# A change to a kernel

A Trainium2 kernel in raw Bass. Each change is traced through the code before it is run; then its result is given, and at the end why.

## The kernel

This version passes the check below. Parts that the changes do not touch are left out, as marked.

~~~python
from contextlib import ExitStack
import numpy as np
import concourse.bass as bass
from concourse import mybir
F32 = mybir.dt.float32
F32R = mybir.dt.float32r
I32 = mybir.dt.int32
U32 = mybir.dt.uint32
ACT = mybir.ActivationFunctionType
ALU = mybir.AluOpType
AX = mybir.AxisListType
P = 128
ITEMS, ITEM_T, D = 64, 32, 512
TOKENS = ITEMS * ITEM_T
C = D // P
N_COND = 8
GROUPS, N_LORA, RANK0 = 8, 16, 32
BI = 4
BT = BI * ITEM_T
NBLK = (ITEMS + N_COND * (BI - 1)) // BI
SLOTS = NBLK * BI
# ... lines 22 to 25 left out
GT = GI * ITEM_T
RANKS = (8, 16, 32, 64)
RMAX = RANKS[-1]
# ... lines 29 to 34 stand in the diff
SUB = TB // P
UNROLL = 4
RING = 4
AHEAD = RING
GPB = TB * GROUPS // TOKENS
R2 = GPB * RANK0
# ... lines 41 to 47 stand in the diff
CONST_AT = {}
_at = 0
for _k, _w in CONST_W.items():
# ... lines 51 to 54 left out
def constants():
    c = np.zeros((P, CONST_N), np.float32)
    def put(name, a):
        a = np.asarray(a, np.float32)
        a = a.reshape(a.shape[0], -1)
        c[:a.shape[0], CONST_AT[name]:CONST_AT[name] + a.shape[1]] = a
    p = np.arange(P)[:, None]
    put("ident", np.eye(P))
    put("item_mask", 0.5 * (p // RANK1 == np.arange(GT)[None] // ITEM_T))
    put("group_mask", p % R2 // RANK0 == np.arange(TB)[None] // (TOKENS // GROUPS))
    put("delta", p % RANK0 == np.arange(RANK0)[None])
    put("ones", np.ones((P, P)))
# ... lines 67 to 72 stand in the diff
    put("slot_no", np.broadcast_to(np.arange(SLOTS), (P, SLOTS)))
    put("dummy", np.broadcast_to(ITEMS + np.arange(SLOTS), (P, SLOTS)))
    put("quadrant", p // ITEM_T == np.arange(BI)[None])
    put("row_in_item", p % ITEM_T)
    put("chunk_row", np.broadcast_to(np.append(np.arange(NF) * N_ADP * RANK1, 0), (P, NF + 1)))
    put("rank_row", p % RANK1)
    return c
def two_layers(nc, a, out):
    with ExitStack() as ctx:
        base = -(-nc.sbuf_base // 64) * 64
        top = {"at": base}
        def sb(name, shape, dt, at=None):
            size = 4 * int(np.prod(shape[1:]))
            if at is None:
                at = top["at"]
                top["at"] = at + -(-size // 32) * 32
            return nc.alloc_sbuf_tensor_at(name, list(shape), dt, offset=at)
# ... lines 90 to 96 left out
        bias = sb("bias", [P, 2 * C + 1], F32)
        k_at = top["at"]
        k_hi, k_lo = pair("kern", [P, C, D])
# ... lines 100 to 109 stand in the diff
        rb_at = top["at"]
        rb_raw = sb("rb_raw", [RMAX, D], F32)
        rb_lo = sb("rb_lo", [RMAX, D], F32R, at=rb_at)
        idx_tab = sb("idx_tab", [P, ITEMS // GI, NF + 1], U32)
        idx_blk = sb("idx_blk", [P, NGT, NF + 1], U32)
        idx_row = sb("idx_row", [P, 2, NGT], U32)
        shared_from = top["at"]
        w_hi = sb("cond_w_hi", [P, N_COND, C * D], F32R)
        w_at = top["at"]
        w_raw = sb("cond_w_raw", [P, N_COND, C * D], F32)
        w_lo = sb("cond_w_lo", [P, N_COND, C * D], F32R, at=w_at)
        xs_at = top["at"]
        xs = sb("xs", [P, RING, D], F32)
        xt_at = top["at"]
        xs_hi, xs_lo = pair("xs_t", [P, AHEAD, D])
        h0_at = top["at"]
# ... lines 126 to 144 stand in the diff
        ids0 = sb("ids0", [ITEMS, 1], I32)
        ids0f = sb("ids0f", [ITEMS, 1], F32)
        ids1 = sb("ids1", [P, GROUPS], I32)
        ids1f = sb("ids1f", [P, GROUPS], F32)
# ... lines 149 to 155 stand in the diff
        over = sb("over", [ITEMS, N_COND, ITEMS // BI], F32)
        nblk = sb("nblk", [ITEMS, N_COND], F32)
        earlier = sb("earlier_n", [ITEMS, N_COND, N_COND], F32)
        start = sb("start", [ITEMS, N_COND], F32)
        place = sb("place", [ITEMS, N_COND], F32)
        own = sb("own", [ITEMS, N_COND], F32)
        slot = sb("slot", [ITEMS, 1], F32)
        perm = sb("perm", [ITEMS, SLOTS], F32)
        item_g = sb("item_g", [P, SLOTS], F32)
        empty = sb("empty", [P, SLOTS], F32)
        dummy = sb("dummy_s", [P, SLOTS], F32)
        item_s = sb("item_s", [P, SLOTS], F32)
        sel_g = sb("sel_g", [P, NBLK, BI], F32)
# ... lines 169 to 174 stand in the diff
        wf_hi = sb("wf_hi", [P, C, D], F32R)
        ra_hi = sb("ra_hi", [P, C, RS], F32R)
        rb_hi = sb("rb_hi", [RMAX, D], F32R)
        tok_at = top["at"]
# ... lines 179 to 182 left out
        x1_lo_at = top["at"]
        x1_lo = sb("x1_lo", [P, C, TB], F32R)
        x1_sum = sb("x1_sum", [P, C, TB], F32, at=x1_lo_at)
        ae_hi, ae_lo = pair("ae", [P, C, 2 * R2])
# ... lines 187 to 190 left out
        tm_at = top["at"]
        tm = sb("tm", [P, TB], F32)
        tg_at = top["at"]
        tg_hi, tg_lo = pair("tg", [P, 2, TB])
        be_at = top["at"]
        td_hi, td_lo = pair("td", [P, TB])
# ... lines 197 to 202 stand in the diff
        ab = sb("ab", [P, 2, NGT, STAB], F32)
        bu_hi, bu_lo = pair("bu", [P, 2, NGT, 2 * P])
        ad_hi, ad_lo = pair("ad", [P, 2, NGT * P])
        scores_at = top["at"]
        silu = sb("silu", [P, TB], F32)
        r64_at = top["at"]
# ... lines 209 to 211 left out
        r64 = sb("r64", [2 * R2, TB], F32, at=r64_at)
        soft = sb("soft", [P, 12, SUB, NR], F32)
        mexp = sb("mexp", [P, SUB, RMAX], F32, at=tm_at)
# ... lines 215 to 220 stand in the diff
        psU = psum("psU", [P, TB])
        psX = psum("psX", [P, TB])
        H0_BANK = (psX, psT, psG, psU)
        A_BANK = (psT, psG, psT, psX)
# ... lines 225 to 235 stand in the diff
            idx_b fix_in at_ps at_hi_s at_lo_s tg_ps tg_m tg_hi_s tg_lo_s bd_hi_s bd_lo_s
            idx_r gu_in dn_in ab_in0 ab_in1 gu_hi_s gu_lo_s bu_hi_s bu_lo_s dn_hi_s dn_lo_s
            ad_ps ad_hi_s ad_lo_s gate_ps up_ps silu_s act_f_s act_hi_s act_lo_s td_ps dn_ps
            td_m td_hi_s td_lo_s h_ps h_hi_s h_lo_s r_ps r_sb sc_ps sc_v exp_s soft_v mexp_s mask_ps
            xa_m xa_hi xa_lo lin_ps x1_sum_s out_ps out_v out_st""".split()
        S = {n: sem(n) for n in names}
        block = ctx.enter_context(nc.Block())
        def value(eng, count):
            return count if isinstance(count, int) else eng.to_reg(count)
        def alone(eng):
            eng.wait_ge(S["const_in"], 16)
        def last(fc, before=0):
# ... lines 248 to 257 left out
        def multiplied(eng):
            eng.wait_ge(S["c_ps"], NBLK)
        def scattered(eng):
            for ring in range(RING):
                eng.wait_ge(S[f"c_st{ring}"], 16 * len(range(ring, NBLK, RING)))
        def token_blocks(eng, body):
            with eng.Fori(0, NTB - 1) as t:
                body(t, True)
            body(NTB - 1, False)
        def ae_of(t):
            return a_eff[:, :, bass.ds(t * R2, R2)].unsqueeze(2).broadcast_to([P, C, 2, R2])
        def doubled(ae):
            return ae[:].rearrange("p c (k n) -> p c k n", k=2)
# ... lines 271 to 298 stand in the diff
                sp.wait_ge(S["x1_hi_s"], C * t)
                sp.wait_ge(S["x1_lo_s"], C * t)
                sp.dma_start(tok[:], h0_rows[bass.ds(t, 1)].rearrange("t p s d -> (t p) s d")
                             ).then_inc(S["h0_in"], 16)
            def load_x(t):
                sp.wait_ge(S["h0t_ps"], C * t + C)
                sp.dma_start(tokf[:], a["x_t"][bass.ds(t, 1), :, :].rearrange("t p (c n) -> (t p) c n", c=C)
# ... lines 306 to 308 left out
            def body(t, more):
                def load(fc, j, par):
                    n = NF * t + fc
                    sp.wait_ge(S["gu_hi_s"], n)
                    sp.wait_ge(S["gu_lo_s"], n)
                    sp.dma_start(gu_raw[:], a["gu"][bass.ds(fc, 1), :, :].rearrange("f p n -> (f p) n")
                                 ).then_inc(S["gu_in"], 16)
                    sp.wait_ge(S["dn_hi_s"], n)
                    sp.wait_ge(S["dn_lo_s"], n)
# ... lines 318 to 323 left out
                for o in range(C):
                    count = value(sp, C * t + o + 1)
                    alone(sp)
                    sp.wait_ge(S["out_v"], count)
# ... lines 328 to 330 left out
            sp.wait_ge(S["out_st"], 16 * C * NTB)
        @block.gpsimd
        def _(pool):
            def low(dst, x, hi, s):
                pool.tensor_tensor(dst, x, hi, ALU.subtract).then_inc(s, 1)
            def gather(b):
                ring = b % RING
                pool.indirect_dma_start(xs[:, ring, :], None, a["x"], bass.IndirectOffsetOnAxis(idx_g[:, b:b + 1], 0)
                                        ).then_inc(S[f"xs_in{ring}"], 16)
# ... lines 340 to 343 left out
            pool.wait_ge(S["idx_ready"], 1)
            for b in range(RING):
                gather(b)
            for b in range(RING, RING + AHEAD):
                pool.wait_ge(S["xs_ps"], b - RING + 1)
                gather(b)
            for b in range(NBLK):
                pool.wait_ge(S["c_out"], b + 1)
                scatter(b)
                if b + RING + AHEAD < NBLK:
                    pool.wait_ge(S["xs_ps"], b + AHEAD + 1)
                    gather(b + RING + AHEAD)
            pool.wait_ge(S["ae_s"], 1)
            low(doubled(ae_lo), ae_of(0), doubled(ae_hi), S["ae_l"])
            multiplied(pool)
            pool.wait_ge(S["idx_tab_ready"], 1)
            def rows(fc, par, n):
                pool.tensor_copy(idx_row[:, par, :].unsqueeze(2), idx_blk[:, :, bass.ds(fc, 1)]
                                 ).then_inc(S["idx_r"], 1)
                count = value(pool, n + 1)
                alone(pool)
                pool.wait_ge(S["idx_r"], count)
# ... lines 366 to 369 left out
            def open_block(t):
# ... lines 371 to 375 left out
                pool.tensor_copy(idx_blk[:], idx_tab[:, bass.ds(t * NGT, NGT), :]).then_inc(S["idx_b"], 1)
                copied, turned, split = value(pool, t + 1), value(pool, 4 * t), value(pool, t)
                alone(pool)
# ... lines 379 to 382 left out
                for g in range(NGT):
                    pool.indirect_dma_start(fix[:, g, :], None, a["fix"],
                                            bass.IndirectOffsetOnAxis(idx_blk[:, g, NF:NF + 1], 0)
# ... lines 386 to 392 stand in the diff
                pool.wait_ge(S["bu_lo_s"], used)
                pool.wait_ge(S["ad_ps"], used)
                rows(0, 0, NF * t)
                rows(1, 1, NF * t + 1)
                if not isinstance(t, int):
# ... lines 398 to 403 stand in the diff
            low(ra_lo[:], ra_raw[:], ra_hi[:], S["wf_lo_s"])
            pool.wait_ge(S["wf_hi_s"], 3)
            low(rb_lo[:], rb_raw[:], rb_hi[:], S["wf_lo_s"])
            def body(t, more):
                def low_gu(par, n):
                    pool.wait_ge(S["gu_hi_s"], n + 1)
                    low(gu_lo[:, par, :], gu_raw[:], gu_hi[:, par, :], S["gu_lo_s"])
                    pool.wait_ge(S["bu_hi_s"], n + 1)
                    low(bu_lo[:, par], ab[:, par, :, P:STAB], bu_hi[:, par], S["bu_lo_s"])
                low_gu(0, NF * t)
                pool.wait_ge(S["bd_hi_s"], t + 1)
                low(bd_lo[:], fix[:, :, 2 * D:FIX], bd_hi[:], S["bd_lo_s"])
# ... lines 416 to 430 left out
                    open_block(t + 1)
            token_blocks(pool, body)
        @block.scalar
# ... lines 434 to 450 stand in the diff
            def high_xs(b):
                act.wait_ge(S["xs_ps"], b + 1)
                if b >= AHEAD:
# ... lines 454 to 498 stand in the diff
                def high_gu(par, n, free, gathers):
                    act.wait_ge(S["gu_in"], 16 * (n + 1))
                    act.wait_ge(S["up_ps"], free)
                    high(gu_hi[:, par, :], gu_raw[:], S["gu_hi_s"])
                    act.wait_ge(S[f"ab_in{par}"], 16 * NGT * gathers)
                    high(bu_hi[:, par], ab[:, par, :, P:STAB], S["bu_hi_s"])
# ... lines 505 to 522 left out
                def step(fc, j, par):
# ... lines 524 to 537 left out
                    act.activation(silu[:], psG[:], ACT.Silu).then_inc(S["silu_s"], 1)
# ... lines 539 to 551 left out
                act.activation(scores[0:RMAX, :], psX[0:RMAX, :], ACT.Copy).then_inc(S["r_sb"], 1)
# ... lines 553 to 562 left out
        def _(dve):
            def low(dst, x, hi, s):
                dve.tensor_tensor(dst, x, hi, ALU.subtract).then_inc(s, 1)
            done = [0]
            def then(ins):
                done[0] += 1
# ... lines 569 to 583 stand in the diff
                                   cst("fours", ITEMS).unsqueeze(1).broadcast_to([ITEMS, N_COND, ITEMS // BI]),
                                   ALU.is_gt))
            then(dve.tensor_reduce(nblk[:], over[:], AX.X, ALU.add))
            then(dve.tensor_tensor(earlier[:], nblk[:].unsqueeze(1).broadcast_to([ITEMS, N_COND, N_COND]),
                                   cst("earlier", ITEMS).rearrange("p (a b) -> p a b", a=N_COND), ALU.mult))
            then(dve.tensor_reduce(start[:], earlier[:], AX.X, ALU.add))
            then(dve.scalar_tensor_tensor(out=place[:], in0=start[:], scalar=float(BI), in1=psX[0:ITEMS, 0:N_COND],
                                          op0=ALU.mult, op1=ALU.add))
# ... lines 592 to 603 stand in the diff
            dve.tensor_tensor(sel_g[:], item_g[:].rearrange("p (b j) -> p b j", j=BI), quad, ALU.mult)
            then(dve.tensor_tensor(sel_s[:], item_s[:].rearrange("p (b j) -> p b j", j=BI), quad, ALU.mult))
            dve.tensor_reduce(row_g[:], sel_g[:], AX.X, ALU.add)
            then(dve.tensor_reduce(row_s[:], sel_s[:], AX.X, ALU.add))
# ... lines 608 to 619 stand in the diff
            def low_xs(b):
                dve.wait_ge(S["xs_hi"], b + 1)
                low(xs_lo[:, b % AHEAD, :], (psG, psU)[b % 2][:], xs_hi[:, b % AHEAD, :], S["xs_lo"])
            def evacuate(b):
                dve.wait_ge(S["c_ps"], b + 1)
# ... lines 625 to 650 stand in the diff
                    dve.wait_ge(S["idx_v"], 1)
                    dve.tensor_scalar(idx_base[:], ids1f[:], float(RANK1), cst("rank_row"), ALU.mult, ALU.add
                                      ).then_inc(S["idx_v"], 1)
                    dve.wait_ge(S["idx_v"], 2)
# ... lines 655 to 660 stand in the diff
            for c in range(C):
                low_h0(0, c)
            def body(t, more):
                def low_at(k):
                    dve.wait_ge(S["at_hi_s"], 4 * t + k + 1)
                    low(at_lo[:, k % 2, :], A_BANK[k][:], at_hi[:, k % 2, :], S["at_lo_s"])
                dve.wait_ge(S["t0_ps"], t + 1)
                dve.tensor_tensor(r64[:], psX[:], cst("group_mask"), ALU.mult).then_inc(S["t0_m"], 1)
                dve.wait_ge(S["be_s"], t + 1)
# ... lines 670 to 674 left out
                for o in range(C):
                    dve.wait_ge(S["x1_ps"], C * t + o + 1)
                    dve.scalar_tensor_tensor(out=tokf[:, o, :], in0=psD[:, o, :], scalar=bias[:, o:o + 1],
                                             in1=tokf[:, o, :], op0=ALU.add, op1=ALU.add).then_inc(S["x1_f"], 1)
# ... lines 679 to 682 left out
                def masked(ps, s):
                    dve.tensor_tensor(tm[:].rearrange("p (g n) -> p g n", g=NGT),
                                      ps.rearrange("p (g n) -> p g n", g=NGT),
                                      cst("item_mask").unsqueeze(1).broadcast_to([P, NGT, GT]),
                                      ALU.mult).then_inc(s, 1)
# ... lines 688 to 698 left out
                def step(fc, j, par):
# ... lines 700 to 705 left out
                    dve.tensor_tensor(act_f[:], psU[:], silu[:], ALU.mult).then_inc(S["act_f_s"], 1)
# ... lines 707 to 755 left out
                dve.tensor_tensor(r64[0:RMAX], psU[0:RMAX, :], scores[0:RMAX, :], ALU.mult).then_inc(S["xa_m"], 1)
# ... lines 757 to 759 left out
                def finish(o):
                    dve.wait_ge(S["out_ps"], C * t + o + 1)
                    dve.scalar_tensor_tensor(out=ob[:, o, :], in0=psD[:, o, :], scalar=bias[:, C + o:C + o + 1],
                                             in1=x1_sum[:, o, :], op0=ALU.add, op1=ALU.add).then_inc(S["out_v"], 1)
# ... lines 764 to 771 left out
        def _(pe):
            ident = cst("ident")
            def product(ps, w, x, start, stop):
                (wh, wl), (xh, xl) = w, x
                pe.matmul(ps, wh, xh, start=start, stop=False, skip_group_check=True)
                pe.matmul(ps, wh, xl, start=False, stop=False, skip_group_check=True)
                return pe.matmul(ps, wl, xh, start=False, stop=stop, skip_group_check=True)
            def both(hi, lo, *ix):
                return hi[ix], lo[ix]
            al = slice(None)
            pe.wait_ge(S["const_in"], 16)
            pe.wait_ge(S["ids_f"], 1)
# ... lines 784 to 798 stand in the diff
                ps = (psG, psU)[c // 2][:, (c % 2) * 256:(c % 2) * 256 + 256]
                for k in range(4):
                    mm = product(ps, both(la_hi, la_lo, al, k, slice(c * P, c * P + P)),
# ... lines 802 to 858 stand in the diff
                pe.wait_ge(S["td_m"], t)
                for c in range(C):
                    if c == C - 1:
                        pe.wait_ge(S["xa_m"], t)
                    for s in range(SUB):
                        mm = pe.transpose(H0_BANK[c][:, s * P:s * P + P], tok[:, s, c * P:c * P + P], ident)
                    mm.then_inc(S["h0t_ps"], 1)
            turn_h0(0)
            def body(t, more):
                def turn_a(k):
                    ps = A_BANK[k]
                    for c in range(C):
                        at = (k // 2) * D + c * P
                        mm = pe.transpose(ps[:, c * P:c * P + P], fix[:, k % 2, at:at + P], ident)
                    mm.then_inc(S["at_ps"], 1)
                pe.wait_ge(S["ae_l"], t + 1)
                for c in range(C):
                    pe.wait_ge(S["h0t_lo"], C * t + c + 1)
                    mm = product(psX[:], both(ae_hi, ae_lo, al, c, al), both(ht_hi, ht_lo, al, c, al),
# ... lines 878 to 884 stand in the diff
                                both(ht_hi, ht_lo, al, c, al), c == 0, False)
                    if o == 0:
                        pe.wait_ge(S["be_l"], t + 1)
                        pe.wait_ge(S["t0_lo"], t + 1)
                    cols = slice(o * P, o * P + P)
                    pe.matmul(psD[:, o, :], be[:, cols], r64_hi[:], start=False, stop=False, skip_group_check=True)
                    pe.matmul(psD[:, o, :], be[0:R2, cols], r64_lo[:], start=False, stop=True, skip_group_check=True
# ... lines 892 to 895 left out
                def ranks(k):
                    pe.wait_ge(S["at_lo_s"], 4 * t + 2 * k + 2)
                    for cs in ((0, 1, 2), (3,)):
                        for g in range(NGT):
                            cols = slice(g * GT, g * GT + GT)
                            for c in cs:
                                if k == 0 and g == 0:
                                    pe.wait_ge(S["x1_lo_s"], C * t + c + 1)
                                mm = product(psD[:, k, cols], both(at_hi, at_lo, al, g, slice(c * P, c * P + P)),
                                             both(x1_hi, x1_lo, al, c, cols), g == 0 and c == 0, c == C - 1)
                    mm.then_inc(S["tg_ps"], 1)
# ... lines 907 to 909 left out
                def down(par, n, opens, closes):
# ... lines 911 to 913 left out
                    for g in range(NGT):
                        cols = slice(g * GT, g * GT + GT)
                        mm = product(psT[:, cols], both(ad_hi, ad_lo, al, par, slice(g * P, g * P + P)),
                                     both(act_hi, act_lo, al, par, cols), opens and g == 0, closes)
                    mm.then_inc(S["td_ps"], 1)
                    pe.wait_ge(S["dn_lo_s"], n)
                    for o in range(C):
                        mm = product(psD[:, o, :], both(dn_hi, dn_lo, al, par, slice(o * P, o * P + P)),
                                     both(act_hi, act_lo, al, par, al), opens, False)
                    mm.then_inc(S["dn_ps"], 1)
                def step(fc, j, par):
                    n = NF * t + fc
                    first = isinstance(fc, int) and fc == 0
                    def turn_down():
                        pe.wait_ge(S["ad_lo_s"], n)
                        for g in range(NGT):
                            mm = pe.transpose(psX[:, g * P:g * P + P], ab[:, par, g, 0:P], ident)
                        mm.then_inc(S["ad_ps"], 1)
# ... lines 932 to 950 left out
                    for k, (ps, s) in enumerate(((psG, "gate_ps"), (psU, "up_ps"))):
                        for g in range(NGT):
                            cols = slice(g * GT, g * GT + GT)
                            mm = product(ps[:, cols], both(bu_hi, bu_lo, al, par, g, slice(k * P, k * P + P)),
                                         both(tg_hi, tg_lo, al, k, cols), False, True)
                        mm.then_inc(S[s], 1)
# ... lines 957 to 963 left out
                for o in range(C):
                    for g in range(NGT):
                        cols = slice(g * GT, g * GT + GT)
                        mm = product(psD[:, o, cols], both(bd_hi, bd_lo, al, g, slice(o * P, o * P + P)),
                                     both(td_hi, td_lo, al, cols), False, True)
                    mm.then_inc(S["h_ps"], 1)
                pe.wait_ge(S["wf_lo_s"], 3)
                for c in range(C):
                    pe.wait_ge(S["h_lo_s"], C * t + c + 1)
                    mm = product(psX[0:RS, :], both(ra_hi, ra_lo, al, c, al), both(ht_hi, ht_lo, al, c, al),
                                 c == 0, c == C - 1)
                mm.then_inc(S["r_ps"], 1)
                def linear(o):
                    for c in range(C):
                        mm = product(psD[:, o, :], both(wf_hi, wf_lo, al, c, slice(o * P, o * P + P)),
# ... lines 979 to 981 left out
                count = value(pe, 2 * t + 1)
                alone(pe)
                pe.wait_ge(S["r_sb"], count)
                for s in range(SUB):
                    mm = pe.transpose(psG[:, s * NR:(s + 1) * NR], scores[RMAX:RS, s * P:(s + 1) * P],
                                      ident[RMAX:RS, RMAX:RS])
                mm.then_inc(S["sc_ps"], 1)
                linear(1)
                linear(2)
                count = value(pe, NR * (t + 1))
                alone(pe)
                pe.wait_ge(S["mexp_s"], count)
                for s in range(SUB):
                    pe.transpose(psU[0:RMAX, s * P:(s + 1) * P], mexp[:, s, :], ident).then_inc(S["mask_ps"], 1)
# ... lines 996 to 1003 left out
def kernel(**inputs):
# ... lines 1005 to 1019 left out
    gate = v["L0_ffn_gate"].reshape(GROUPS, 4, N_LORA // 4)
# ... lines 1021 to 1058 left out
~~~

## The check

Each version is built for the chip and then run in the instruction-level simulator with its race detector on. The run must end, and the outputs must be finite and agree with the reference within bounds. A version can fail by a data race, a semaphore race, a deadlock, NaN or inf, wrong values, a read of memory that it has not written, or a refusal by the build. The simulator fills memory that was never written with NaN and refuses most reads of bytes that still belong to an earlier tile. The race detector takes semaphore waits and drains, with what follows from them, as order. Queue order serves between TensorE's matmuls and transposes, except in the row-tile case below; on another engine it does not order a compute instruction's write after an earlier compute instruction's read, whatever the distance. It also counts as data races, when nothing orders them, two engines on one PSUM bank and 32-partition quadrant, reads included; two matmuls from different row tiles of one tiling mode into one bank and quadrant; and two Pool instructions in which different Q7 cores both read or both write the same 16 partitions, the cores being counted from each operand's start partition. A wait on an engine's compute instruction covers its earlier compute instructions. Most reads of SBUF or PSUM bytes last written under another tensor's name are refused, padding included.

## Change 1, to the kernel above

~~~diff
--- before.py
+++ after.py
@@ -29,6 +29,7 @@
 NR = len(RANKS)
 RS = RMAX + NR
 LINKS = 9 + NR
+SORTED = 23
 TB = 512
 NTB = TOKENS // TB
 NGT = TB // GT
@@ -41,7 +42,7 @@
 STAB = 3 * P
 FIX = 3 * D
 CONST_W = {
-    "adapter_no": N_COND, "before": ITEMS, "ones": P, "fours": ITEMS // BI, "earlier": N_COND * N_COND,
+    "adapter_no": N_COND, "adapter_eighth": N_COND, "before": ITEMS, "ones": P, "fours": ITEMS // BI, "earlier": N_COND * N_COND,
     "slot_no": SLOTS, "delta": RANK0, "item_no": P, "dummy": SLOTS, "quadrant": BI, "row_in_item": 1, "ident": P,
     "item_mask": GT, "group_mask": TB, "chunk_row": NF + 1, "rank_row": 1,
 }
@@ -67,6 +68,7 @@
     put("before", np.arange(ITEMS)[:, None] < np.arange(ITEMS)[None])
     put("item_no", np.broadcast_to(np.arange(ITEMS)[:, None], (ITEMS, P)))
     put("adapter_no", np.broadcast_to(np.arange(N_COND), (P, N_COND)))
+    put("adapter_eighth", np.broadcast_to(np.arange(N_COND) / N_COND, (P, N_COND)))
     put("fours", np.broadcast_to(BI * np.arange(ITEMS // BI), (P, ITEMS // BI)))
     e = np.arange(N_COND)
     put("earlier", np.broadcast_to((e[None] < e[:, None]).reshape(1, -1), (P, N_COND ** 2)))
@@ -100,10 +102,14 @@
         kfold = sb("kfold", [P, C, D], F32, at=k_at)
         kraw = sb("kraw", [P, C, D], F32, at=k_at + 4 * C * D)
         a_eff = sb("a_eff", [P, C, GROUPS * RANK0], F32)
+        b_eff_at = top["at"]
         b_eff = sb("b_eff", [R2, NTB, D], F32)
+        lora_a = sb("lora_a", [P, 4, D], F32, at=b_eff_at)
+        la_lo = sb("lora_a_lo", [P, 4, D], F32R, at=b_eff_at)
+        la_hi = sb("lora_a_hi", [P, 4, D], F32R, at=k_at)
         wf_at = top["at"]
-        wf_raw = sb("wf_raw", [P, C, D], F32)
-        wf_lo = sb("wf_lo", [P, C, D], F32R, at=wf_at)
+        wf_lo = sb("wf_lo", [P, C, D], F32R)
+        lora_b = sb("lora_b", [P, 4, D], F32, at=wf_at)
         ra_at = top["at"]
         ra_raw = sb("ra_raw", [P, C, RS], F32)
         ra_lo = sb("ra_lo", [P, C, RS], F32R, at=ra_at)
@@ -126,19 +132,14 @@
         h0 = sb("h0", [P, RING, D], F32)
         small_at = top["at"]
         slot_bytes = 4 * C * D
-        la_hi = sb("lora_a_hi", [P, 4, D], F32R, at=shared_from + 6 * slot_bytes)
-        lb_hi = sb("lora_b_hi", [P, 4, D], F32R, at=shared_from + 7 * slot_bytes)
-        lora_a = sb("lora_a", [P, 4, D], F32, at=w_at + 6 * slot_bytes)
-        la_lo = sb("lora_a_lo", [P, 4, D], F32R, at=w_at + 6 * slot_bytes)
-        lora_b = sb("lora_b", [P, 4, D], F32, at=w_at + 7 * slot_bytes)
-        lb_lo = sb("lora_b_lo", [P, 4, D], F32R, at=w_at + 7 * slot_bytes)
+        wf_raw = sb("wf_raw", [P, C, D], F32, at=xt_at + AHEAD * 4 * D)
         sh_at = xt_at + 2 * 4 * D
         sh = sb("shared", [RANK0, 2, D], F32, at=sh_at)
         sh_lo = sb("shared_lo", [RANK0, 2, D], F32R, at=sh_at)
         sh_hi = sb("shared_hi", [RANK0, 2, D], F32R, at=xt_at + AHEAD * 4 * D + 2 * 4 * D)
-        gsel = sb("gsel", [P, 4, GROUPS * RANK0], F32, at=h0_at)
-        g_lo = sb("gsel_lo", [P, 4, GROUPS * RANK0], F32R, at=h0_at)
-        g_hi = sb("gsel_hi", [P, 4, GROUPS * RANK0], F32R, at=h0_at + 4 * 4 * GROUPS * RANK0)
+        gsel = sb("gsel", [P, 4, GROUPS * RANK0], F32, at=xs_at)
+        g_lo = sb("gsel_lo", [P, 4, GROUPS * RANK0], F32R, at=xs_at)
+        g_hi = sb("gsel_hi", [P, 4, GROUPS * RANK0], F32R, at=xs_at + 4 * 4 * GROUPS * RANK0)
         assert 2 * 4 * GROUPS * RANK0 <= RING * D
         top["at"] = small_at
         gate_v = sb("gate_v", [P, 4, GROUPS], F32)
@@ -149,7 +150,8 @@
         idx_base = sb("idx_base", [P, GROUPS], F32)
         idx_g = sb("idx_g", [P, NBLK], U32)
         idx_s = sb("idx_s", [P, NBLK], U32)
-        blk_adp = sb("blk_adp", [1, SLOTS], I32)
+        blk_w = sb("blk_w", [1, SLOTS], I32)
+        w_order = sb("w_order", [1, N_COND], I32)
         cond_top = top["at"]
         top["at"] = w_at + 5 * slot_bytes
         onehot = sb("onehot", [ITEMS, N_COND], F32)
@@ -169,6 +171,14 @@
         sel_s = sb("sel_s", [P, NBLK, BI], F32)
         row_g = sb("row_g", [P, NBLK], F32)
         row_s = sb("row_s", [P, NBLK], F32)
+        key = sb("key", [ITEMS, N_COND], F32)
+        ahead = sb("ahead", [ITEMS, N_COND, N_COND], F32)
+        w_slot = sb("w_slot", [ITEMS, N_COND], F32)
+        own_w = sb("own_w", [ITEMS, N_COND], F32)
+        item_w = sb("item_w", [ITEMS, 1], F32)
+        at_slot = sb("at_slot", [1, N_COND, N_COND], F32)
+        order_n = sb("order_n", [1, N_COND, N_COND], F32)
+        order_f = sb("order_f", [1, N_COND], F32)
         assert top["at"] <= w_at + 6 * slot_bytes
         assert cond_top <= nc.sbuf_usable_end
         top["at"] = shared_from
@@ -197,6 +207,7 @@
         be = sb("be", [2 * R2, D], F32R, at=be_at)
         bd_hi, bd_lo = pair("bd", [P, NGT, D])
         gu_raw = sb("gu_raw", [P, 2 * D], F32)
+        gu_at = top["at"]
         gu_hi, gu_lo = pair("gu", [P, 2, 2 * D])
         dn_raw = sb("dn_raw", [P, D], F32)
         dn_hi, dn_lo = pair("dn", [P, 2, D])
@@ -215,6 +226,8 @@
         main_top = top["at"]
         assert main_top <= nc.sbuf_usable_end
         ob = sb("out_b", [P, C, TB], F32, at=tg_at)
+        lb_hi = sb("lora_b_hi", [P, 4, D], F32R, at=tg_at)
+        lb_lo = sb("lora_b_lo", [P, 4, D], F32R, at=gu_at)
         psD = psum("psD", [P, 4, TB])
         psT = psum("psT", [P, TB])
         psG = psum("psG", [P, TB])
@@ -225,11 +238,11 @@
         def cst(name, rows=P):
             return const[0:rows, CONST_AT[name]:CONST_AT[name] + CONST_W[name]]
         h0_dram = nc.dram_tensor("h0_scratch", [TOKENS + SLOTS * ITEM_T, D], F32, kind="Internal").ap()
-        names = """ids0_in const_in prep_in small_in lora_a_in lora_b_in kraw_in late_in
+        names = """ids0_in const_in shared_in gate_in small_in lora_a_in lora_b_in kraw_in late_in
             w_in0 w_in1 w_in2 w_in3 w_in4 w_in5 w_in6 w_in7
-            ids_f sort_v sort_ps1 sort_ps2 idx_ready idx_v idx_tab_ready
-            gsel_f prep_hi la_hi_s la_lo_s lb_hi_s lb_lo_s sh_lo_s g_lo_s
-            kern_ps kfold_s kern_f kern_hi kern_lo aeff_ps beff_ps aeff_done beff_done
+            ids_f sort_v sort_ps1 sort_ps2 sort_ps3 order_ready blk_ready idx_ready idx_v idx_tab_ready
+            gsel_f sh_hi_s g_hi_s la_hi_s la_lo_s lb_hi_s lb_lo_s sh_lo_s g_lo_s
+            kern_ps kfold_s kern_f kern_hi kern_lo aeff_ps beff_ps aeff_done beff_even beff_odd
             w_hi_s w_lo_s xs_in0 xs_in1 xs_in2 xs_in3 xs_ps xs_hi xs_lo c_ps c_out c_st0 c_st1 c_st2 c_st3
             wf_hi_s wf_lo_s
             h0_in h0t_ps h0t_hi h0t_lo ae_s be_s ae_l be_l x_in t0_ps t0_m t0_hi t0_lo x1_ps x1_f x1_hi_s x1_lo_s
@@ -271,28 +284,29 @@
         @block.sync
         def _(sp):
             sp.dma_start(ids0[:], a["ids0"]).then_inc(S["ids0_in"], 16)
+            sp.dma_start(sh[:], a["shared"]).then_inc(S["shared_in"], 16)
             sp.dma_start(const[:, 0:CONST_EARLY], a["const"][:, 0:CONST_EARLY]).then_inc(S["const_in"], 16)
-            sp.dma_start(sh[:], a["shared"]).then_inc(S["prep_in"], 16)
-            sp.dma_start(gate_v[:], a["gate"]).then_inc(S["prep_in"], 16)
             sp.dma_start(lora_a[:], a["lora_a"]).then_inc(S["lora_a_in"], 16)
-            sp.dma_start(lora_b[:], a["lora_b"]).then_inc(S["lora_b_in"], 16)
-            def load_w(e):
-                sp.dma_start(w_raw[:, e, :], a["cond_w"][e]).then_inc(S[f"w_in{e}"], 16)
-            for e in range(5):
-                load_w(e)
             sp.dma_start(kraw[:], a["kern"]).then_inc(S["kraw_in"], 16)
-            sp.wait_ge(S["idx_ready"], 1)
-            load_w(5)
+            sp.dma_start(gate_v[:], a["gate"]).then_inc(S["gate_in"], 16)
+            def load_w(k):
+                e = sp.value_load(w_order[0:1, k:k + 1], min_val=0, max_val=N_COND - 1)
+                sp.dma_start(w_raw[:, k, :], a["cond_w"][bass.ds(e, 1), :, :].rearrange("e p n -> (e p) n")
+                             ).then_inc(S[f"w_in{k}"], 16)
+            sp.wait_ge(S["order_ready"], 1)
+            for k in range(5):
+                load_w(k)
+            sp.wait_ge(S["blk_ready"], 1)
+            for k in range(5, N_COND):
+                load_w(k)
             sp.dma_start(const[:, CONST_EARLY:], a["const"][:, CONST_EARLY:]).then_inc(S["small_in"], 16)
             sp.dma_start(ids1[:], a["ids1"]).then_inc(S["small_in"], 16)
             sp.dma_start(bias[:], a["bias"]).then_inc(S["small_in"], 16)
-            sp.wait_ge(S["aeff_ps"], 2)
-            load_w(6)
-            sp.wait_ge(S["beff_ps"], NTB)
-            load_w(7)
-            sp.dma_start(wf_raw[:], a["wf"]).then_inc(S["late_in"], 16)
+            sp.dma_start(lora_b[:], a["lora_b"]).then_inc(S["lora_b_in"], 16)
             sp.dma_start(ra_raw[:], a["ra"]).then_inc(S["late_in"], 16)
             sp.dma_start(rb_raw[:], a["rb"]).then_inc(S["late_in"], 16)
+            multiplied(sp)
+            sp.dma_start(wf_raw[:], a["wf"]).then_inc(S["late_in"], 16)
             scattered(sp)
             h0_rows = h0_dram[0:TOKENS, :].rearrange("(t s p) d -> t p s d", s=SUB, p=P)
             def load_h0(t):
@@ -386,7 +400,7 @@
                                             ).then_inc(S["fix_in"], 16)
                 if isinstance(t, int):
                     scattered(pool)
-                    pool.wait_ge(S["beff_ps"], NTB)
+                    pool.wait_ge(S["beff_ps"], NTB // 2)
                 used = value(pool, NF * t)
                 alone(pool)
                 pool.wait_ge(S["bu_hi_s"], used)
@@ -398,6 +412,7 @@
                     pool.wait_ge(S["ae_s"], t + 1)
                     low(doubled(ae_lo), ae_of(t), doubled(ae_hi), S["ae_l"])
             open_block(0)
+            pool.wait_ge(S["lb_lo_s"], 1)
             pool.wait_ge(S["wf_hi_s"], 1)
             low(wf_lo[:], wf_raw[:], wf_hi[:], S["wf_lo_s"])
             pool.wait_ge(S["wf_hi_s"], 2)
@@ -434,17 +449,11 @@
         def _(act):
             def high(dst, x, s):
                 act.activation(dst, x, ACT.Copy).then_inc(s, 1)
-            act.wait_ge(S["prep_in"], 32)
-            high(sh_hi[:], sh[:], S["prep_hi"])
-            act.wait_ge(S["gsel_f"], 1)
-            high(g_hi[:], gsel[:], S["prep_hi"])
-            act.wait_ge(S["lora_a_in"], 16)
-            high(la_hi[:], lora_a[:], S["la_hi_s"])
+            act.wait_ge(S["shared_in"], 16)
+            high(sh_hi[:], sh[:], S["sh_hi_s"])
             for c in range(C):
                 act.wait_ge(S["kern_ps"], c + 1)
                 act.activation(kfold[:, c, :], psD[:, c, :], ACT.Copy).then_inc(S["kfold_s"], 1)
-            act.wait_ge(S["lora_b_in"], 16)
-            high(lb_hi[:], lora_b[:], S["lb_hi_s"])
             def high_w(e):
                 act.wait_ge(S[f"w_in{e}"], 16)
                 high(w_hi[:, e, :], w_raw[:, e, :], S["w_hi_s"])
@@ -454,45 +463,50 @@
                     act.wait_ge(S["c_ps"], b - AHEAD + 1)
                 high(xs_hi[:, b % AHEAD, :], (psG, psU)[b % 2][:], S["xs_hi"])
             high_w(0)
+            high_xs(0)
+            high_xs(1)
+            high_w(1)
+            high_xs(2)
+            high_xs(3)
+            high_w(2)
+            high_w(3)
+            for b in range(NBLK):
+                if b + AHEAD < NBLK:
+                    high_xs(b + AHEAD)
+                if b + AHEAD < N_COND:
+                    high_w(b + AHEAD)
+                if b == 12:
+                    act.wait_ge(S["kern_f"], 1)
+                    act.wait_ge(S["lora_a_in"], 16)
+                    high(la_hi[:], lora_a[:], S["la_hi_s"])
+            act.wait_ge(S["gsel_f"], 1)
+            high(g_hi[:], gsel[:], S["g_hi_s"])
+            multiplied(act)
+            act.wait_ge(S["lora_b_in"], 16)
+            high(lb_hi[:], lora_b[:], S["lb_hi_s"])
             for j in range(2):
                 act.wait_ge(S["aeff_ps"], j + 1)
                 act.activation(a_eff[:, 2 * j:2 * j + 2, :],
                                (psG if j == 0 else psU)[:].rearrange("p (c n) -> p c n", c=2), ACT.Copy
                                ).then_inc(S["aeff_done"], 1)
-            high_w(1)
-            high_w(2)
-            high_xs(0)
-            high_xs(1)
-            high_w(3)
-            act.wait_ge(S["beff_ps"], NTB)
-            for j in range(NTB):
-                act.activation(b_eff[:, j, :], psD[0:R2, j, :], ACT.Copy).then_inc(S["beff_done"], 1)
-            high_xs(2)
-            high_xs(3)
-            high_w(4)
-            high_w(5)
-            high_w(6)
-            high_w(7)
-            for b in range(NBLK):
-                if b + AHEAD < NBLK:
-                    high_xs(b + AHEAD)
-                if b == 7:
-                    act.wait_ge(S["kern_f"], 1)
-                    high(k_hi[:], kraw[:], S["kern_hi"])
-            multiplied(act)
+            act.wait_ge(S["aeff_done"], 2)
+            high(doubled(ae_hi), ae_of(0), S["ae_s"])
+            high(k_hi[:], kraw[:], S["kern_hi"])
             act.wait_ge(S["late_in"], 48)
-            high(doubled(ae_hi), ae_of(0), S["ae_s"])
             high(wf_hi[:], wf_raw[:], S["wf_hi_s"])
             high(ra_hi[:], ra_raw[:], S["wf_hi_s"])
             high(rb_hi[:], rb_raw[:], S["wf_hi_s"])
+            for j in range(NTB // 2):
+                act.wait_ge(S["beff_ps"], j + 1)
+                act.activation(b_eff[:, 2 * j, :], psD[0:R2, j, :], ACT.Copy).then_inc(S["beff_even"], 1)
+            act.wait_ge(S["beff_even"], 1)
+            high(be[0:R2], b_eff[:, 0, :], S["be_s"])
             def high_h0(t):
                 act.wait_ge(S["lin_ps"], t)
                 for c in range(C):
                     act.wait_ge(S["h0t_ps"], C * t + c + 1)
                     high(ht_hi[:, c, :], H0_BANK[c][:], S["h0t_hi"])
             high_h0(0)
-            act.wait_ge(S["beff_done"], NTB)
-            high(be[0:R2], b_eff[:, 0, :], S["be_s"])
             def body(t, more):
                 act.wait_ge(S["t0_m"], t + 1)
                 high(r64_hi[:], r64[:], S["t0_hi"])
@@ -569,15 +583,12 @@
                 ins.then_inc(S["sort_v"], 1)
                 dve.wait_ge(S["sort_v"], done[0])
             dve.wait_ge(S["ids0_in"], 16)
+            then(dve.tensor_copy(ids0f[:], ids0[:]))
+            dve.wait_ge(S["sh_hi_s"], 1)
+            low(sh_lo[:], sh[:], sh_hi[:], S["sh_lo_s"])
             dve.wait_ge(S["const_in"], 16)
-            then(dve.tensor_copy(ids0f[:], ids0[:]))
             dve.tensor_scalar(onehot[:], cst("adapter_no", ITEMS), ids0f[:], None, ALU.is_equal
                               ).then_inc(S["ids_f"], 1)
-            dve.wait_ge(S["prep_in"], 32)
-            dve.tensor_tensor(gsel[:].rearrange("p k (g r) -> p (k g) r", r=RANK0),
-                              cst("delta").unsqueeze(1).broadcast_to([P, 4 * GROUPS, RANK0]),
-                              gate_v[:].rearrange("p k g -> p (k g)").unsqueeze(2).broadcast_to([P, 4 * GROUPS, RANK0]),
-                              ALU.mult).then_inc(S["gsel_f"], 1)
             dve.wait_ge(S["sort_ps1"], 1)
             then(dve.tensor_tensor(over[:], psX[0:ITEMS, N_COND:2 * N_COND].unsqueeze(2)
                                    .broadcast_to([ITEMS, N_COND, ITEMS // BI]),
@@ -592,12 +603,22 @@
             then(dve.tensor_tensor(own[:], place[:], onehot[:], ALU.mult))
             then(dve.tensor_reduce(slot[:], own[:], AX.X, ALU.add))
             then(dve.tensor_scalar(perm[:], cst("slot_no", ITEMS), slot[:], None, ALU.is_equal))
-            dve.wait_ge(S["prep_hi"], 1)
-            low(sh_lo[:], sh[:], sh_hi[:], S["sh_lo_s"])
+            then(dve.scalar_tensor_tensor(out=key[:], in0=psX[0:ITEMS, N_COND:2 * N_COND], scalar=0.0,
+                                          in1=cst("adapter_eighth", ITEMS), op0=ALU.is_equal, op1=ALU.add))
+            square = [ITEMS, N_COND, N_COND]
+            then(dve.tensor_tensor(ahead[:], key[:].unsqueeze(1).broadcast_to(square),
+                                   key[:].unsqueeze(2).broadcast_to(square), ALU.is_lt))
+            then(dve.tensor_reduce(w_slot[:], ahead[:], AX.X, ALU.add))
+            square[0] = 1
+            then(dve.tensor_tensor(at_slot[:], w_slot[0:1].unsqueeze(1).broadcast_to(square),
+                                   cst("adapter_no", 1).unsqueeze(2).broadcast_to(square), ALU.is_equal))
+            then(dve.tensor_tensor(order_n[:], at_slot[:], cst("adapter_no", 1).unsqueeze(1).broadcast_to(square),
+                                   ALU.mult))
+            then(dve.tensor_reduce(order_f[:], order_n[:], AX.X, ALU.add))
+            dve.tensor_copy(w_order[:], order_f[:]).then_inc(S["order_ready"], 1)
             dve.wait_ge(S["sort_ps2"], 1)
-            dve.tensor_copy(blk_adp[:], psX[0:1, 2 * SLOTS:3 * SLOTS])
-            then(dve.tensor_copy(item_g[:], psX[:, 0:SLOTS]))
-            then(dve.tensor_scalar(empty[:], psX[:, SLOTS:2 * SLOTS], -1.0, 1.0, ALU.mult, ALU.add))
+            then(dve.tensor_copy(item_g[:], psT[:, 0:SLOTS]))
+            then(dve.tensor_scalar(empty[:], psT[:, SLOTS:2 * SLOTS], -1.0, 1.0, ALU.mult, ALU.add))
             then(dve.tensor_tensor(dummy[:], empty[:], cst("dummy"), ALU.mult))
             then(dve.tensor_tensor(item_s[:], item_g[:], dummy[:], ALU.add))
             quad = cst("quadrant").unsqueeze(1).broadcast_to([P, NBLK, BI])
@@ -608,12 +629,10 @@
             dve.tensor_scalar(idx_g[:], row_g[:], float(ITEM_T), cst("row_in_item"), ALU.mult, ALU.add)
             dve.tensor_scalar(idx_s[:], row_s[:], float(ITEM_T), cst("row_in_item"), ALU.mult, ALU.add
                               ).then_inc(S["idx_ready"], 1)
-            dve.wait_ge(S["prep_hi"], 2)
-            low(g_lo[:], gsel[:], g_hi[:], S["g_lo_s"])
-            dve.wait_ge(S["la_hi_s"], 1)
-            low(la_lo[:], lora_a[:], la_hi[:], S["la_lo_s"])
-            dve.wait_ge(S["lb_hi_s"], 1)
-            low(lb_lo[:], lora_b[:], lb_hi[:], S["lb_lo_s"])
+            then(dve.tensor_tensor(own_w[:], w_slot[:], onehot[:], ALU.mult))
+            then(dve.tensor_reduce(item_w[:], own_w[:], AX.X, ALU.add))
+            dve.wait_ge(S["sort_ps3"], 1)
+            dve.tensor_copy(blk_w[:], psT[0:1, 2 * SLOTS:3 * SLOTS]).then_inc(S["blk_ready"], 1)
             def low_w(e):
                 dve.wait_ge(S["w_hi_s"], e + 1)
                 low(w_lo[:, e, :], w_raw[:, e, :], w_hi[:, e, :], S["w_lo_s"])
@@ -625,26 +644,37 @@
                 if b >= RING:
                     dve.wait_ge(S[f"c_st{b % RING}"], 16 * (b // RING))
                 dve.tensor_copy(h0[:, b % RING, :], psD[:, b % 4, :]).then_inc(S["c_out"], 1)
-            for e in range(3):
-                low_w(e)
+            low_w(0)
             low_xs(0)
             low_xs(1)
-            low_w(3)
+            low_w(1)
             low_xs(2)
             low_xs(3)
-            for e in range(4, N_COND):
-                low_w(e)
+            low_w(2)
+            low_w(3)
             for b in range(NBLK):
                 evacuate(b)
                 if b + AHEAD < NBLK:
                     low_xs(b + AHEAD)
-                if b == 5:
+                if b + AHEAD < N_COND:
+                    low_w(b + AHEAD)
+                if b == 9:
                     dve.wait_ge(S["kraw_in"], 16)
                     dve.wait_ge(S["kfold_s"], C)
                     dve.tensor_tensor(kraw[:], kfold[:], kraw[:], ALU.add).then_inc(S["kern_f"], 1)
-                if b == 8:
-                    dve.wait_ge(S["kern_hi"], 1)
-                    low(k_lo[:], kraw[:], k_hi[:], S["kern_lo"])
+                if b == 14:
+                    dve.wait_ge(S["la_hi_s"], 1)
+                    low(la_lo[:], lora_a[:], la_hi[:], S["la_lo_s"])
+                if b == NBLK - AHEAD:
+                    dve.wait_ge(S["gate_in"], 16)
+                    dve.wait_ge(S["xs_ps"], NBLK)
+                    dve.tensor_tensor(gsel[:].rearrange("p k (g r) -> p (k g) r", r=RANK0),
+                                      cst("delta").unsqueeze(1).broadcast_to([P, 4 * GROUPS, RANK0]),
+                                      gate_v[:].rearrange("p k g -> p (k g)").unsqueeze(2)
+                                      .broadcast_to([P, 4 * GROUPS, RANK0]), ALU.mult).then_inc(S["gsel_f"], 1)
+                if b == NBLK - AHEAD + 1:
+                    dve.wait_ge(S["g_hi_s"], 1)
+                    low(g_lo[:], gsel[:], g_hi[:], S["g_lo_s"])
                 if b == 11:
                     dve.wait_ge(S["small_in"], 48)
                     dve.tensor_copy(ids1f[:], ids1[:]).then_inc(S["idx_v"], 1)
@@ -655,6 +685,13 @@
                     dve.tensor_tensor(idx_tab[:], idx_base[:].unsqueeze(2).broadcast_to([P, GROUPS, NF + 1]),
                                       cst("chunk_row").unsqueeze(1).broadcast_to([P, GROUPS, NF + 1]), ALU.add
                                       ).then_inc(S["idx_tab_ready"], 1)
+            dve.wait_ge(S["lb_hi_s"], 1)
+            low(lb_lo[:], lora_b[:], lb_hi[:], S["lb_lo_s"])
+            dve.wait_ge(S["kern_hi"], 1)
+            low(k_lo[:], kraw[:], k_hi[:], S["kern_lo"])
+            for j in range(NTB // 2):
+                dve.wait_ge(S["beff_ps"], j + 1)
+                dve.tensor_copy(b_eff[:, 2 * j + 1, :], psD[R2:2 * R2, j, :]).then_inc(S["beff_odd"], 1)
             def low_h0(t, c):
                 dve.wait_ge(S["h0t_hi"], C * t + c + 1)
                 low(ht_lo[:, c, :], H0_BANK[c][:], ht_hi[:, c, :], S["h0t_lo"])
@@ -784,15 +821,61 @@
             pe.matmul(psX[0:ITEMS, 0:N_COND], cst("before", ITEMS), onehot[:], start=True, stop=True)
             pe.matmul(psX[0:ITEMS, N_COND:2 * N_COND], cst("ones", ITEMS)[:, 0:ITEMS], onehot[:],
                       start=True, stop=True).then_inc(S["sort_ps1"], 1)
-            pe.wait_ge(S["sort_v"], 9)
-            pe.matmul(psX[:, 0:SLOTS], cst("item_no", ITEMS), perm[:], start=True, stop=True)
-            pe.matmul(psX[:, SLOTS:2 * SLOTS], cst("ones", ITEMS), perm[:], start=True, stop=True)
-            pe.matmul(psX[0:1, 2 * SLOTS:3 * SLOTS], ids0f[:], perm[:], start=True, stop=True
-                      ).then_inc(S["sort_ps2"], 1)
-            pe.wait_ge(S["sh_lo_s"], 1)
-            for c in range(C):
+            def fold(c):
+                pe.wait_ge(S["sh_lo_s"], 1)
                 product(psD[:, c, :], both(sh_hi, sh_lo, al, 0, slice(c * P, c * P + P)),
                         both(sh_hi, sh_lo, al, 1, al), True, True).then_inc(S["kern_ps"], 1)
+            fold(0)
+            fold(1)
+            pe.wait_ge(S["sort_v"], 9)
+            pe.matmul(psT[:, 0:SLOTS], cst("item_no", ITEMS), perm[:], start=True, stop=True)
+            pe.matmul(psT[:, SLOTS:2 * SLOTS], cst("ones", ITEMS), perm[:], start=True, stop=True
+                      ).then_inc(S["sort_ps2"], 1)
+            fold(2)
+            fold(3)
+            pe.wait_ge(S["sort_v"], SORTED)
+            pe.matmul(psT[0:1, 2 * SLOTS:3 * SLOTS], item_w[:], perm[:], start=True, stop=True
+                      ).then_inc(S["sort_ps3"], 1)
+            def turn(b):
+                pe.wait_ge(S[f"xs_in{b % RING}"], 16 * (b // RING + 1))
+                if b >= 2:
+                    pe.wait_ge(S["xs_lo"], b - 1)
+                for c in range(C):
+                    mm = pe.transpose((psG, psU)[b % 2][:, c * P:c * P + P], xs[:, b % RING, c * P:c * P + P], ident)
+                mm.then_inc(S["xs_ps"], 1)
+            def adapter(b):
+                return pe.value_load(blk_w[0:1, b * BI:b * BI + 1], min_val=0, max_val=N_COND - 1)
+            def cond(b, e):
+                if b < N_COND:
+                    count = value(pe, e + 1)
+                    alone(pe)
+                    pe.wait_ge(S["w_lo_s"], count)
+                else:
+                    pe.wait_ge(S["w_lo_s"], N_COND)
+                pe.wait_ge(S["xs_lo"], b + 1)
+                if b < C:
+                    pe.wait_ge(S["kfold_s"], b + 1)
+                else:
+                    pe.wait_ge(S["c_out"], b - 3)
+                ps = psD[:, b % 4, :]
+                for c in range(C):
+                    w = [v[:, bass.ds(e, 1), c * D:(c + 1) * D].rearrange("p e n -> p (e n)") for v in (w_hi, w_lo)]
+                    xh, xl = xs_hi[:, b % AHEAD, c * P:c * P + P], xs_lo[:, b % AHEAD, c * P:c * P + P]
+                    pe.matmul(ps, xh, w[0], start=c == 0, stop=False)
+                    pe.matmul(ps, xl, w[0], start=False, stop=False)
+                    mm = pe.matmul(ps, xh, w[1], start=False, stop=c == C - 1)
+                mm.then_inc(S["c_ps"], 1)
+            turn(0)
+            turn(1)
+            turn(2)
+            pe.wait_ge(S["blk_ready"], 1)
+            e = adapter(0)
+            for b in range(NBLK):
+                after = adapter(b + 1) if b + 1 < NBLK else None
+                cond(b, e)
+                if b + 3 < NBLK:
+                    turn(b + 3)
+                e = after
             pe.wait_ge(S["g_lo_s"], 1)
             pe.wait_ge(S["la_lo_s"], 1)
             for c in range(C):
@@ -802,57 +885,14 @@
                                  both(g_hi, g_lo, al, k, al), k == 0, k == 3)
                 if c % 2:
                     mm.then_inc(S["aeff_ps"], 1)
-            def turn(b):
-                pe.wait_ge(S[f"xs_in{b % RING}"], 16 * (b // RING + 1))
-                if b >= 2:
-                    pe.wait_ge(S["xs_lo"], b - 1)
-                for c in range(C):
-                    mm = pe.transpose((psG, psU)[b % 2][:, c * P:c * P + P], xs[:, b % RING, c * P:c * P + P], ident)
-                mm.then_inc(S["xs_ps"], 1)
-            def adapter(b):
-                return pe.value_load(blk_adp[0:1, b * BI:b * BI + 1], min_val=0, max_val=N_COND - 1)
-            def cond(b, e):
-                if b < N_COND:
-                    count = value(pe, e + 1)
-                    alone(pe)
-                    pe.wait_ge(S["w_lo_s"], count)
-                else:
-                    pe.wait_ge(S["w_lo_s"], N_COND)
-                pe.wait_ge(S["xs_lo"], b + 1)
-                if b >= 4:
-                    pe.wait_ge(S["c_out"], b - 3)
-                ps = psD[:, b % 4, :]
-                for c in range(C):
-                    w = [v[:, bass.ds(e, 1), c * D:(c + 1) * D].rearrange("p e n -> p (e n)") for v in (w_hi, w_lo)]
-                    xh, xl = xs_hi[:, b % AHEAD, c * P:c * P + P], xs_lo[:, b % AHEAD, c * P:c * P + P]
-                    pe.matmul(ps, xh, w[0], start=c == 0, stop=False)
-                    pe.matmul(ps, xl, w[0], start=False, stop=False)
-                    mm = pe.matmul(ps, xh, w[1], start=False, stop=c == C - 1)
-                mm.then_inc(S["c_ps"], 1)
-            def b_gated(j):
+            pe.wait_ge(S["c_out"], NBLK)
+            pe.wait_ge(S["lb_lo_s"], 1)
+            for j in range(NTB // 2):
                 for k in range(4):
-                    mm = product(psD[0:R2, j, :], both(g_hi, g_lo, al, k, slice(j * R2, (j + 1) * R2)),
+                    mm = product(psD[:, j, :], both(g_hi, g_lo, al, k, slice(j * P, j * P + P)),
                                  both(lb_hi, lb_lo, al, k, al), k == 0, k == 3)
                 mm.then_inc(S["beff_ps"], 1)
             pe.wait_ge(S["aeff_done"], 2)
-            turn(0)
-            turn(1)
-            pe.wait_ge(S["lb_lo_s"], 1)
-            pe.wait_ge(S["kfold_s"], C)
-            for j in range(NTB):
-                b_gated(j)
-            turn(2)
-            turn(3)
-            pe.wait_ge(S["idx_ready"], 1)
-            pe.wait_ge(S["beff_done"], NTB)
-            e = adapter(0)
-            for b in range(NBLK):
-                after = adapter(b + 1) if b + 1 < NBLK else None
-                cond(b, e)
-                if b + AHEAD < NBLK:
-                    turn(b + AHEAD)
-                e = after
-            pe.wait_ge(S["c_out"], NBLK)
             def turn_h0(t):
                 pe.wait_ge(S["h0_in"], 16 * (t + 1))
                 pe.wait_ge(S["r_sb"], 2 * t)
@@ -878,7 +918,9 @@
                                  c == 0, c == C - 1)
                 mm.then_inc(S["t0_ps"], 1)
                 pe.wait_ge(S["out_v"], C * t)
-                pe.wait_ge(S["beff_done"], NTB)
+                pe.wait_ge(S["beff_even"], NTB // 2)
+                pe.wait_ge(S["beff_odd"], NTB // 2)
+                pe.wait_ge(S["kern_lo"], 1)
                 for o in range(C):
                     for c in range(C):
                         product(psD[:, o, :], both(k_hi, k_lo, al, c, slice(o * P, o * P + P)),
~~~

### Trace

1. Hunks, in order.
 - Constants: `SORTED = 23`; an early constant `adapter_eighth`, 8 columns.
 - Layout: `lora_a`/`la_lo` over `b_eff`; `la_hi` over `k_hi`/`kfold`; `lora_b` over `wf_lo`; `wf_raw` moved to `xt_at + AHEAD * 4 * D`; `gsel`/`g_lo`/`g_hi` moved to `xs_at`; `lb_hi` at `tg_at`; `lb_lo` at `gu_at`. New `w_order`, `blk_w` and sort scratch.
 - Semaphores: `prep_*` and `beff_done` are split; `order_ready`, `blk_ready`, `sort_ps3` are new.
 - SP: weights load in computed order; `wf_raw` loads after `multiplied(sp)`.
 - Pool: waits `beff_ps` 2 and `lb_lo_s` 1.
 - ACT, DVE, PE: the A and B folds move to the end of the adapter loop; the B product covers 128 rows in two matmul groups; the sort results move from `psX` to `psT`.

2. Sizes. NTB = 4, R2 = 64, NBLK = 22, SLOTS = 88. `idx_tab` takes `ITEMS // GI` = GROUPS = 8, so GI = 8, GT = 256, NGT = 2.

3. Is `SORTED` right? `then` runs: ids0f 1, over 2, nblk 3, earlier 4, start 5, place 6, own 7, slot 8, perm 9, key 10, ahead 11, w_slot 12, at_slot 13, order_n 14, order_f 15, item_g 16, empty 17, dummy 18, item_s 19, sel_s 20, row_s 21, own_w 22, item_w 23. PE's wait for 9 still means `perm`. At 23 the DVE reads of `psT` are over, so the third matmul into `psT` meets no reader.

4. Is the order right? `key` is e/8, plus 1 for an unused adapter. `ahead[i,j]` is key[j] < key[i], so its sum is the rank; `order_n` inverts it. Block b < 8 has rank at most b, so `w_lo_s` of `e + 1` names a weight that is scheduled. `key` has only one PSUM tensor input, as VectorE requires.

5. Scratch. It starts in slot 5 of `w_raw` and is well below 8192 bytes (the largest are 512 and 352). `load_w(5)` waits for `blk_ready`, DVE's last use after `sort_ps3`; `w_order` lies outside it. Closed.

6. Loop start. PE turns 0, 1, 2, then runs cond(0), which needs w_lo 1 and xs_lo 1, both before DVE's `low_xs(2)`. turn(3) follows cond(0), so `low_xs(3)` can proceed; cond(1) needs w_lo 2, already given. `kfold_s` b+1 protects `psD` bank b for b < 4. A middle trip, b = 9: `kern_f` needs only `kraw_in` and `kfold_s` 4. ACT's b = 12 takes `kern_f` and makes `la_hi`; DVE's b = 14 takes it after `low_xs(18)`, which ACT reaches later than `la_hi`. No cycle.

7. Loop end. At b = 18 DVE waits for `xs_ps` 22; turn(21) follows cond(18) and needs xs_lo 20, which was given at b = 16. `gsel` (4096 bytes) and `g_hi` (4096) fill exactly `xs`, whose reads are covered. At b = 19 it waits for `g_hi_s`, which ACT gives after `gsel_f`. cond(21) needs c_out 18, given. The last blocks drain.

8. Aliases. `la_hi` waits for `kern_f`, after `kfold` is read; `k_hi` waits for `aeff_ps` 2, after `la_hi` is read. `b_eff` is written after `beff_ps`, which covers the earlier A product. `lb_hi` is written after `multiplied(act)` and `lb_lo` after it. `wf_lo` waits for `lb_lo_s`. These are ordered.

9. PSUM for B. ACT reads `psD[0:R2, j]` and DVE `psD[R2:2 * R2, j]`: different quadrants of a bank, which the Trainium skill's PSUM page reports clean. PE reuses `psD` only after `beff_even`, `beff_odd` 2 and `kern_lo`.

10. `wf_raw`. It covers `xs_lo`: w_hi and w_raw take 131072 bytes, `xs` 8192, `xs_hi` 8192, so offsets 147456 to 155648 from `shared_from`. It loads after all conditional products. But `top["at"] = shared_from` also lays out the main loop there, and the old `wf_raw` had bytes outside it. Which main buffer is written before Pool's `low(wf_lo[:], wf_raw[:], ...)` has read it?

11. Main layout from printed shapes: wf_hi 8192, ra_hi 1088, rb_hi 2048. Lines 179-182 are left out; tok and tokf (sharing), the ht pair and x1_hi fit them: 32768. x1_lo 8192, ae pair 4096: 56384. Lines 187-190 are left out; fix 12288, at pair 8192 and r64_hi/r64_lo 4096 fit: 80960. tm, tg, td, bd: 103488. gu_raw, gu: 123968. dn_raw, dn: 134208. ab to 140352, bu to 148544, ad to 152640, silu to 154688. So `r64_at` is about 154688, below 155648. The hidden sizes are inferred from the uses, so this is likely rather than proved.

12. Does order close it? DVE's first `dve.tensor_tensor(r64[:], psX[:], ...)` waits for `t0_ps` 1. PE's t0 waits for `ae_l` and `h0t_lo`. Pool gives `ae_l` before `open_block(0)`, hence before its `wf_lo` subtraction. ACT's read of `wf_raw` precedes its `high_h0(0)`, so ACT is ordered; Pool's read is not. PE meets `wf_lo_s` 3 only at the block's end. Nothing printed makes DVE wait for Pool's read of the tail of `wf_raw`.

13. Other overlaps there: `bu_lo` is Pool's own later write, and `silu` needs gate products that use `gu_lo`, later on Pool. A shift of 960 to 7104 bytes in the hidden lines would clear `r64` without bringing `ab` in; beyond that, the `ab` gathers in `open_block(0)` would hit `wf_raw` instead, also before Pool reads it.

14. Weighing. Sort, loop and folds close. The exposed access is the moved `wf_raw`: Pool reads it late while DVE may write `r64` over its tail without any wait. The forecast is a data race, with real doubt because some sizes are not printed.

Verdict before the run: it fails with a data race (chance of passing: 38 in 100).

### Result

The version read memory that it had not written, or went out of bounds.

~~~text
RuntimeError: Attempt to read data for sbuf tensor wf_raw_76 (id: 33) accessed memory that's potentially conflicting with
  - r64_159 (line 91, 
~~~

## Trying a fix

Steps 10 to 12 found it: `wf_raw_76` is the moved `wf_raw`, read by Pool for `wf_lo`, and `r64_159` is DVE's `r64`. The message is cut after `line 91, `. DVE has to wait for `wf_lo_s` 1; that also gates the later `ad`, `bu` and `silu` writes.

~~~diff
--- before.py
+++ after.py
@@ -698,4 +698,5 @@
             for c in range(C):
                 low_h0(0, c)
+            dve.wait_ge(S["wf_lo_s"], 1)
             def body(t, more):
                 def low_at(k):
~~~

The first `r64` write now follows Pool's read, and ACT's later writes follow `t0_m`. Pool reaches the subtraction through `beff_ps`, `lb_lo_s` and `wf_hi_s`, none of which needs DVE's block body, so no cycle appears. The `ab` gathers probably end below `wf_raw` and wait for `beff_ps` 2 before they overwrite the gate tables. Unprinted sizes, or a fault that stood behind this one, remain the risk. Chance of passing: 82 in 100.

The patched version passed the check.

The run confirms that ordering `r64` after Pool's subtraction cures the fault; the patched version was not run on a chip. It gives up the overlap of `wf_lo` with the first group-mask multiply. "DVE has to wait" is too strong: PE could wait for `wf_lo_s` 1 before its first `t0_ps` product. That `ad`, `bu` and `silu` writes are gated rests partly on left-out lines.

## Why change 1 failed

A write over a reused buffer must be ordered after every engine's last read of it, and in this check queue order does not give that to a compute instruction's write after an earlier compute instruction's read, even on the writer's own engine, TensorE apart; the check adds that most reads of bytes last written under another tensor's name are refused. In the original kernel `wf_raw` lay before `shared_from`, sharing only with `wf_lo`.

A chip would be exposed to the same fault (not run): the Trainium skill's architecture page says engines synchronize only through semaphores.

The trace in hindsight. Steps 10 to 12 reached the cause; step 14 drew the wrong outcome from it: "DVE may write `r64` over its tail without any wait. The forecast is a data race". It assumed that an unordered pair must be reported as a race and did not ask what the simulator does if the write runs first. The check states that "Most reads of SBUF or PSUM bytes last written under another tensor's name are refused". Before Pool's read stand the `fix` gathers and two `rows` calls, for which DVE's first write of `r64` does not wait. An early `r64` was therefore a plain possibility, although printed code does not fix the timing.

Step 7 has a slip: `xs_lo` 20 is given at b = 15, by `low_xs(19)`, not at b = 16. Step 13 passes over the `ad` pair, which by step 11's own sums (148544 to 152640) lies wholly under `wf_raw`; whether it is written early is not shown. It also clears `bu_lo` because that is Pool's own later write, but the check does not let queue order on Pool order a write after an earlier read. In the patched version `bu_lo` waits for `bu_hi_s`, which ACT gives after `t0_m` and so after DVE's wait for `wf_lo_s` 1. The patched version leaves these overlaps in place and orders the first `r64` write after Pool's read.

To carry over. When a staging buffer is moved into space that a later phase reuses, check that each reader's last use is ordered before the first write of every buffer laid over it. Where none is, ask also what the checker reports if the write runs first.
